# Two-layer graph attention network with edge features over windowed destination sums

A Trainium2 kernel in raw Bass, and a series of changes to it. Each change is traced through the code, then its result is given.

The kernel builds padded edge tables, then runs a node stage and an edge stage for each of two layers, and a final stage that divides, adds the skip input and stores. An edge stage walks 116 superblocks of 1792 edges, and each engine runs its own list of stages, whose leads say how many superblocks ahead of the current cycle a stage works. The sync engine loads indices, destinations and edge attributes into rings of four slots, GpSimd gathers node rows, the vector engine computes scores, scans and one-hot masks, the scalar engine takes exponentials and evacuates sums, and the tensor engine adds messages into windows of 64 destinations in PSUM. Nothing but counting semaphores orders the engines within a stage, so the stage functions wait for counts that are computed from their superblock or window number.

## The inputs

The reference program's inputs, by name, type and shape:

~~~text
x: float32 [6250, 256]
src: int32 [206250]
dst: int32 [206250]
edge_attr_2: float32 [206250, 2]
edge_attr_64: float32 [206250, 64]
L0_gnn_W_w: float32 [256, 256]
L0_gnn_We_w: float32 [64, 256]
L0_gnn_a_src: float32 [8, 32]
L0_gnn_a_dst: float32 [8, 32]
L0_gnn_a_edge: float32 [8, 32]
L1_gnn_W_forward: float32 [64, 256]
L1_gnn_W_reverse: float32 [64, 256]
L1_gnn_attn_forward: float32 [1, 4, 64]
~~~

## The kernel

This version passes the check below. Parts that the changes do not touch are left out, as marked.

~~~python
from contextlib import ExitStack
import concourse.bass as bass
from concourse import mybir
F32 = mybir.dt.float32
I32 = mybir.dt.int32
BF16 = mybir.dt.bfloat16
ALU = mybir.AluOpType
ACT = mybir.ActivationFunctionType
AX_X = mybir.AxisListType.X
P = 128
N = 6250
E = 206250
D = 256
EF = 64
EPS = 1e-5
H0, F0 = 8, 32
H1, F1 = 4, 64
RING = 4
J = 14
SB = P * J
KSB = -(-E // SB)
KSB += -KSB % RING
FRONT = KSB * SB - E
assert 0 < FRONT < SB
W = D + 8
W1 = 2 * F1 + 2 * H1
WIN = 64
MAX_WINDOWS = KSB + N // WIN + 1
NROWS = 6400
TILES = N // P
LAST0 = N - P
BIG = 1.0e30
NO_NODE = -1.0
def ge(eng, sem, value):
    if not isinstance(value, int) or value > 0:
        eng.wait_ge(sem, value)
def bc(ap, shape, *axes):
    for a in axes:
        ap = ap.unsqueeze(a)
    return ap.to_broadcast(shape)
class Chain:
    def __init__(self, eng, sem):
        self.eng, self.sem, self.base, self.n = eng, sem, 0, 0
    def start(self, base):
        self.base, self.n = base, 0
    def done(self, ins):
        self.n += 1
        ins.then_inc(self.sem, 1)
        return self.n
    def after(self, n=None):
        ge(self.eng, self.sem, self.base + (self.n if n is None else n))
def bank(nc, ctx, name, shape):
    size = 1
    for n in shape[1:]:
        size *= n
    whole = ctx.enter_context(nc.psum_tensor(name, [P, -(-size // 512) * 512], F32))
# ... lines 57 to 66 left out
def edge_tables(nc, src, dst, dst_f, src_pad, acc, adst, keep):
    with ExitStack() as ctx:
        def sb(name, shape, dt=F32):
            return ctx.enter_context(nc.sbuf_tensor(name, shape, dt))
        def sem(name):
            return ctx.enter_context(nc.semaphore(name))
        R = 125
# ... lines 74 to 86 left out
        ends_ps = ctx.enter_context(nc.psum_tensor("et_ends_ps", [P, 2 * KSB], F32))
# ... lines 88 to 98 left out
        def _(sp):
            sp.dma_start(edges[:], dst.rearrange("(p e) -> p e", p=R)).then_inc(s_dst, 16)
            sp.wait_ge(s_set, 1)
            with nc.allow_non_contiguous_dma(reason="one element per superblock"):
                body = dst[SB - FRONT:E]
                sp.dma_start(ends_i[:, 1:KSB], body.rearrange("(k e) -> k e", e=SB)[:, 0:1]
                             .rearrange("k e -> e k")).then_inc(s_ends, 16)
                sp.dma_start(ends_i[:, KSB + 1:2 * KSB], body.rearrange("(k e) -> k e", e=SB)[:, SB - 1:SB]
                             .rearrange("k e -> e k")).then_inc(s_ends, 16)
            sp.dma_start(ends_i[:, KSB:KSB + 1], dst[SB - FRONT - 1:SB - FRONT].unsqueeze(0)).then_inc(s_ends, 16)
            sp.dma_start(src_pad[FRONT:FRONT + E].rearrange("(p e) -> p e", p=R),
                         src.rearrange("(p e) -> p e", p=R)).then_inc(s_out, 16)
            sp.wait_ge(s_pads, 4)
            sp.dma_start(src_pad[0:FRONT].unsqueeze(0), pad_i[:]).then_inc(s_out, 16)
            sp.dma_start(dst_f[0:FRONT + 1].unsqueeze(0), pad_f[:]).then_inc(s_out, 16)
            sp.dma_start(dst_f[FRONT + 1 + E:FRONT + 1 + E + J + 1].unsqueeze(0), pad_f[:, 0:J + 1]).then_inc(s_out, 16)
            n_out = 4
            for a in acc:
                sp.dma_start(a.rearrange("(p r) c -> p r c", p=P),
                             bc(zero[:], [P, NROWS // P, W], 1)).then_inc(s_out, 16)
                n_out += 1
            sp.dma_start(adst[N:NROWS, :].rearrange("(p r) c -> p (r c)", p=50), zero_bf[0:50, :]).then_inc(s_out, 16)
            sp.wait_ge(s_float, 1)
            sp.dma_start(dst_f[FRONT + 1:FRONT + 1 + E].rearrange("(p e) -> p e", p=R), edges_f[:]).then_inc(s_out, 16)
            n_out += 2
            sp.wait_ge(s_out, 16 * n_out)
        @block.gpsimd
        def _(pool):
            nc.gpsimd.iota(rowid[:], pattern=[[0, 1]], base=0, channel_multiplier=1,
                           allow_small_or_imprecise_dtypes=True).then_inc(s_rowid, 1)
        @block.vector
        def _(dve):
# ... lines 131 to 150 left out
            step.after()
            step.done(nc.vector.tensor_scalar(span_f[:, KSB:2 * KSB], span_f[:, 0:KSB], 1.0, None, ALU.add))
            step.after()
            step.done(nc.vector.tensor_tensor_scan(span_f[:, 0:KSB], ones[:], span_f[:, KSB:2 * KSB], 0.0,
# ... lines 155 to 166 left out
        def _(pe):
            pe.wait_ge(s_dve, 5)
            nc.tensor.matmul(ends_ps[:], ones_row[:], ends_f[:], start=True, stop=True).then_inc(s_bc, 1)
def over_tiles(eng, stages):
    lags = max(lag for lag, _ in stages)
    assert lags <= RING
    def step(u, s):
        for lag, fn in stages:
            t = u - lag
            if not isinstance(u, int):
                fn(t, (s - lag) % RING, t * P)
            elif 0 <= t <= TILES:
# ... lines 179 to 187 left out
def use_of(t, s):
    return t // RING + 1 if isinstance(t, int) else (t - s) // RING + 1
def node_stage(nc, layer, x, acc0, x1, table, adst, weights, keep):
    second = layer == 1
    cols = W + H0 if not second else W1
    width = W if not second else W1
    tag = f"n{layer}_"
    CH = TILES // 4
    with ExitStack() as ctx:
        def sb(name, shape, dt=F32):
            return ctx.enter_context(nc.sbuf_tensor(tag + name, shape, dt))
        def sem(name):
            return ctx.enter_context(nc.semaphore(tag + name))
        def ps(name, shape):
            return bank(nc, ctx, tag + name, shape)
# ... lines 203 to 216 left out
        w_ps = ps("w_ps", [P, 512])
        if not second:
            w_in = sb("w_in", [P, 2, D])
            a_row = sb("a_row", [P, 3, D])
# ... lines 221 to 248 left out
        s_st = [sem(f"stored{s}") for s in range(RING)]
        if not second:
            s_split = sem("split_steps")
            s_parts = sem("parts_ready")
# ... lines 253 to 262 left out
        STORES = 1 if second else 2
        def tiles_of(a, n):
            return a[n * CH * P:(n + 1) * CH * P, :].rearrange("(t p) c -> p t c", p=P)
        @block.sync
        def _(sp):
            for n in range(4):
                sp.dma_start(xs[:, n * CH:(n + 1) * CH, :], tiles_of(x, n)).then_inc(s_x[n], 16)
            sp.dma_start(xs[:, TILES, :], x[LAST0:N, :]).then_inc(s_x[4], 16)
            if not second:
                sp.dma_start(w_in[:], weights["W"].rearrange("(c p) n -> p c n", p=P)).then_inc(s_w, 16)
                for n, a in enumerate(("a_src", "a_dst", "a_edge")):
                    sp.dma_start(a_row[:, n, :], bc(weights[a].rearrange("h f -> (h f)"), [P, D], 0)).then_inc(s_w, 16)
                for half in range(2):
                    sp.dma_start(we[EF * half:EF * half + EF, :], weights["We"]).then_inc(s_w, 16)
            else:
                sp.dma_start(w_in[:, 0, :], weights["Wf"]).then_inc(s_w, 16)
                sp.dma_start(w_in[:, 1, :], weights["Wr"]).then_inc(s_w, 16)
                with nc.allow_non_contiguous_dma(reason="256 weights, turned"):
                    sp.dma_start(a_row[:], weights["attn"][0].rearrange("h f -> f h")).then_inc(s_w, 16)
                def load(t, s, r0):
                    ge(sp, s_low, t - RING + 1)
                    sp.dma_start(sums[s][:], acc0[bass.ds(r0, P), :]).then_inc(s_sums[s], 16)
                over_tiles(sp, [(0, load)])
                sp.wait_ge(s_new, TILES + 1)
                for n in range(4):
                    sp.dma_start(tiles_of(x1, n), xs[:, n * CH:(n + 1) * CH, :]).then_inc(s_x1, 16)
                sp.wait_ge(s_x1, 64)
                sp.dma_start(x1[LAST0:N, :], xs[:, TILES, :]).then_inc(s_x1, 16)
                sp.wait_ge(s_x1, 80)
        @block.gpsimd
        def _(pool):
            make_identity(nc, pool, ident, s_id)
        @block.vector
        def _(dve):
            V = nc.vector
            stat_c = Chain(dve, s_stat)
            def statistics(t, s):
# ... lines 300 to 306 left out
                c.done(V.tensor_copy(mean[:, bass.ds(t, 1)], mv[b][:, 0:1]))
                V.tensor_scalar(var_eps[:, bass.ds(t, 1)], mv[b][:, 1:2], EPS, None, ALU.add).then_inc(s_var, 1)
            if not second:
                for n in range(4):
                    dve.wait_ge(s_x[n], 16)
# ... lines 312 to 316 left out
            else:
                agg_c, upd_c = Chain(dve, s_agg), Chain(dve, s_upd)
                heads = lambda ap: ap.rearrange("p (h f) -> p h f", h=H0)
                def divide(t, s, r0):
                    c = agg_c
                    c.start(3 * t)
                    dve.wait_ge(s_sums[s], 16 * use_of(t, s))
                    c.done(V.tensor_scalar(den[:, 0:H0], sums[s][:, D:D + H0], 1e-30, None, ALU.max))
                    c.after()
                    c.done(V.reciprocal(den[:, H0:2 * H0], den[:, 0:H0]))
# ... lines 327 to 329 left out
                    c.after()
                    V.tensor_scalar(low[s][:], agg[s][:], 0.0, None, ALU.min).then_inc(s_low, 1)
                def update(t, s, r0):
                    c, xt = upd_c, xs[:, bass.ds(t, 1), :].rearrange("p o d -> p (o d)")
# ... lines 334 to 346 left out
            step = Chain(dve, s_wdve)
            if not second:
                dve.wait_ge(s_w, 96)
                step.done(V.memset(keep["edge_w"][:], 0.0))
# ... lines 351 to 371 left out
            def normalize(t, s, r0):
                ge(dve, s_hTp, t - RING + 1)
                V.tensor_scalar(h[s][:], xs[:, bass.ds(t, 1), :].rearrange("p o d -> p (o d)"), mean[:, bass.ds(t, 1)],
                                rstd[:, bass.ds(t, 1)], ALU.subtract, ALU.mult).then_inc(s_h, 1)
# ... lines 376 to 393 left out
        def _(pe):
            pe.wait_ge(s_id, 2)
            if second:
                pe.wait_ge(s_w, 48)
                for c in range(2):
                    cs = slice(c * P, (c + 1) * P)
                    o = c * W1
                    for n in range(2):
                        nc.tensor.transpose(w_ps[:, o + n * F1:o + (n + 1) * F1], w_in[:, n, cs], ident[0:F1, 0:F1])
                        last = nc.tensor.matmul(w_ps[:, o + 2 * F1 + n * H1:o + 2 * F1 + (n + 1) * H1],
                                                w_in[:, n, cs], a_row[:], start=True, stop=True)
                    last.then_inc(s_wps, 1)
            pe.wait_ge(s_rhs, 3)
            def turn(t, s, r0):
                pe.wait_ge(s_h, t + 1)
                ge(pe, s_hT, t - 1)
                for c in range(2):
                    last = nc.tensor.transpose(hT_ps[s % 2][:, c, :], h[s][:, c * P:(c + 1) * P], ident[:])
                last.then_inc(s_hTp, 1)
            def product(t, s, r0):
                pe.wait_ge(s_hT, t + 1)
                ge(pe, s_row, t - 1)
                for c in range(2):
                    last = nc.tensor.matmul(row_ps[s % 2], hT[s][:, c, :], rhs[:, c, :], start=(c == 0), stop=(c == 1))
                last.then_inc(s_rowp, 1)
            over_tiles(pe, [(0, turn), (1, product)])
        @block.scalar
        def _(act):
            if second:
                def low_exps(t, s, r0):
                    act.wait_ge(s_low, t + 1)
                    ge(act, s_new, t - RING + 1)
                    nc.scalar.activation(low_exp[s][:], low[s][:], ACT.Exp).then_inc(s_exp, 1)
                over_tiles(act, [(0, low_exps)])
            act.wait_ge(s_var, TILES + 1)
            nc.scalar.activation(std[:], var_eps[:], ACT.Sqrt).then_inc(s_std, 1)
            def relu(t, s, r0):
                act.wait_ge(s_hTp, t + 1)
                ge(act, s_rowp, t - RING + 1)
                nc.scalar.activation(hT[s][:], hT_ps[s % 2], ACT.Relu).then_inc(s_hT, 1)
            def copy_row(t, s, r0):
                act.wait_ge(s_rowp, t + 1)
                ge(act, s_st[s], 16 * STORES * (use_of(t, s) - 1))
                nc.scalar.copy(row[s][:], row_ps[s % 2]).then_inc(s_row, 1)
            def store(t, s, r0):
                if isinstance(t, int) and t == TILES:
                    act.wait_ge(s_st[(TILES - 1) % RING], 16 * STORES * use_of(TILES - 1, (TILES - 1) % RING))
                act.wait_ge(s_row, t + 1)
                act.dma_start(table[bass.ds(r0, P), :], row[s][:, 0:width]).then_inc(s_st[s], 16)
                if not second:
                    act.wait_ge(s_parts, t + 1)
                    act.dma_start(adst[bass.ds(r0, P), :], parts[s][:]).then_inc(s_st[s], 16)
            over_tiles(act, [(0, relu), (1, copy_row), (3, store)])
            for s in range(RING):
                act.wait_ge(s_st[s], 16 * STORES * (-(-(TILES + 1 - s) // RING)))
def edge_stage(nc, layer, table, dst_f, src_pad, attr, adst, acc, keep, gmax, rings):
    first_layer = layer == 0
    H = H0 if first_layer else H1
    TW = W if first_layer else W1
    HJ = H * J
    AF = EF if first_layer else 2
    tag = f"e{layer}_"
    with ExitStack() as ctx:
        def sb(name, shape, dt=F32):
            return ctx.enter_context(nc.sbuf_tensor(tag + name, shape, dt))
        def sem(name):
            return ctx.enter_context(nc.semaphore(tag + name))
        def ps(name, shape):
            return bank(nc, ctx, tag + name, shape)
# ... lines 463 to 500 left out
        carry_ps = ps("carry_ps", [1, W])
        if first_layer:
            old = sb("old", [P, H])
            both = sb("both", [P, 2, H, J])
# ... lines 505 to 530 left out
        s_pool_setup = sem("pool_setup")
        s_idx, s_dwin, s_att, s_rows = rings
        s_go = sem("slot_granted")
        s_gate = sem("gate")
# ... lines 535 to 550 left out
        s_stored = sem("stored")
        if first_layer:
            s_dstbc = [sem(f"dst_bc_in{b}") for b in range(2)]
            s_adw = sem("adst_win_in")
# ... lines 555 to 568 left out
        SCAN = 11 if first_layer else 17
        MAX = 13 if first_layer else 6
        FRESH = 2 if first_layer else 3
        def over_superblocks(eng, stages):
            def cycle(u, s):
                for lead, fn in stages:
                    if not isinstance(u, int) or 0 <= u + lead < KSB:
                        fn(u + lead, (s + lead) % RING)
            for u in range(-max(lead for lead, _ in stages), RING):
                cycle(u, u % RING)
            with eng.Fori(1, KSB // RING - 1) as i:
                for s in range(RING):
                    cycle(RING * i + s, s)
            for u in range(KSB - RING, KSB):
                cycle(u, u % RING)
        def use(k, s, ring):
            before = 0 if first_layer else KSB // ring
            return before + (k // ring + 1 if isinstance(k, int) else (k - s) // ring + 1)
        def att_landed(k, s):
            return 16 * use(k, s, RING) + (16 * (layer + 1) if s == 0 else 0)
        def window_bounds(eng, k):
            lo = eng.value_load(keep["win_i"][0:1, bass.ds(k, 1)], min_val=0, max_val=MAX_WINDOWS)
            hi = eng.value_load(keep["win_i"][0:1, bass.ds(k + 1, 1)], min_val=1, max_val=MAX_WINDOWS)
            return lo, hi
        def window_row(eng, base, w, lo):
            return nc.s_assert_within(eng.snap(base + (w - lo) * WIN), 0, NROWS - WIN, skip_runtime_bounds_check_because=
                                      "a window begins at most WIN after its superblock's last destination")
        @block.sync
        def _(sp):
            def load(k, s):
                n = use(k, s, RING)
                e0 = SB * k
                ge(sp, s_rows[s], 16 * J * (n - 1))
                sp.dma_start(idx[s][:], src_pad[bass.ds(e0, SB)].rearrange("(p j) -> p j", p=P)).then_inc(s_idx[s], 16)
                ge(sp, s_scan, (k - RING + 1) * SCAN)
                sp.dma_start(dwin[s][:, 0:J], dst_f[bass.ds(e0, SB)].rearrange("(p j) -> p j", p=P))\
                  .then_inc(s_dwin[s], 16)
                sp.dma_start(dwin[s][:, J:J + 2], dst_f[bass.ds(e0 + J, SB)].rearrange("(p j) -> p j", p=P)[:, 0:2])\
                  .then_inc(s_dwin[s], 16)
                ge(sp, s_att_used, k - RING + 1)
                if isinstance(k, int) and k == 0:
                    p0, j0 = FRONT // J, FRONT % J
                    part = J - j0
                    sp.wait_ge(s_setup, 1)
                    sp.dma_start(att[s][p0:p0 + 1, j0:J, :], attr[0:part, :].unsqueeze(0)).then_inc(s_att[s], 16)
                    sp.dma_start(att[s][p0 + 1:P, :, :], attr[part:SB - FRONT, :].rearrange("(p j) c -> p j c", j=J))\
                      .then_inc(s_att[s], 16)
                else:
                    sp.dma_start(att[s][:], attr[bass.ds(e0 - FRONT, SB), :].rearrange("(p j) c -> p j c", j=J))\
                      .then_inc(s_att[s], 16)
            def load_dst_bc(k, s):
                ge(sp, s_dstbc_used, k - 1)
                b = s % 2
                sp.dma_start(dst_bc[b][:], bc(dst_f[bass.ds(SB * k + 1, SB)], [WIN, SB], 0)).then_inc(s_dstbc[b], 16)
            def first_adst(k, s):
                base = sp.value_load(keep["base_i"][0:1, bass.ds(k, 1)], min_val=0, max_val=N - 1)
                lo, _ = window_bounds(sp, k)
                if not isinstance(k, int) or k > 0:
                    sp.wait_ge(s_adw, (lo + k) * 16)
                sp.dma_start(adst_win[:], adst[bass.ds(base, WIN), :]).then_inc(s_adw, 16)
            def next_adst(k, s):
                base = sp.value_load(keep["base_i"][0:1, bass.ds(k, 1)], min_val=0, max_val=N - 1)
                lo, hi = window_bounds(sp, k)
                with sp.Fori(lo, hi) as w:
                    row = window_row(sp, base, w + 1, lo)
                    sp.wait_ge(s_adw, (w + (k + 1)) * 16)
                    sp.sem_inc(s_gate, 1)
                    sp.wait_ge(s_spread, w + 1)
                    sp.dma_start(adst_win[:], adst[bass.ds(row, WIN), :]).then_inc(s_adw, 16)
            over_superblocks(sp, [(RING, load)] + (
                [(RING, load_dst_bc), (RING - 1, next_adst), (RING, first_adst)] if first_layer else []))
            if first_layer:
                _, hi = window_bounds(sp, KSB - 1)
                sp.wait_ge(s_adw, (hi + KSB) * 16)
                sp.sem_inc(s_gate, 1)
        @block.gpsimd
        def _(pool):
            make_identity(nc, pool, ident, s_pool_setup)
            nc.gpsimd.iota(iota[:], pattern=[[1, WIN]], base=0, channel_multiplier=0,
                           allow_small_or_imprecise_dtypes=True).then_inc(s_pool_setup, 1)
            nc.gpsimd.iota(rowid[:], pattern=[[0, 1]], base=0, channel_multiplier=1,
                           allow_small_or_imprecise_dtypes=True).then_inc(s_pool_setup, 1)
            def gather(k, s):
                pool.wait_ge(s_idx[s], 16 * use(k, s, RING))
                ge(pool, s_msg, k - RING + 1)
                pool.sem_inc(s_go, 1)
                for j in range(J):
                    pool.indirect_dma_start(rows[s][:, j, :], None, table[:, :],
                                            bass.IndirectOffsetOnAxis(ap=idx[s][:, j:j + 1], axis=0))\
                        .then_inc(s_rows[s], 16)
            over_superblocks(pool, [(0, gather)])
            if not first_layer:
                pool.wait_ge(s_scan, KSB * SCAN)
                nc.gpsimd.partition_all_reduce(gmax[:], keep["gmax_part"][:], P, bass.bass_isa.ReduceOp.max)\
                    .then_inc(s_go, 1)
                pool.wait_ge(s_go, KSB + 1)
        @block.vector
        def _(dve):
            V = nc.vector
# ... lines 668 to 677 left out
            def scores_and_scans(k, s):
# ... lines 679 to 681 left out
                dve.wait_ge(s_dwin[s], 32 * n)
                if not first_layer:
                    ge(dve, s_fresh, FRESH * (k - 1) + 1)
                c.done(V.tensor_scalar(drel[s][:], dw[:, 0:J + 1], keep["base_f"][:, bass.ds(k, 1)], None, ALU.subtract))
                c.done(V.tensor_copy(last_rel[s][:], keep["last_rel"][:, bass.ds(k, 1)]))
                c.done(V.tensor_scalar(headmask[:], dw[:, 1:J + 1], dw[:, 0:1], -BIG, ALU.not_equal, ALU.mult))
# ... lines 688 to 690 left out
                c.done(V.tensor_scalar(link[:, 0:HJ].rearrange("p (h j) -> p h j", h=H)[:, :, 1:J],
                                       bc(cut[:, 1:J], [P, H, J - 1], 1), -BIG, None, ALU.mult))
                c.done(V.tensor_copy(edge_links[:, 0, :], headmask[:, J - 1:J].to_broadcast([P, H])))
                c.done(V.tensor_copy(edge_links[:, 1, :], tailmask[:, 0:1].to_broadcast([P, H])))
                ge(dve, s_z, 2 * k)
                dve.wait_ge(s_rows[s], 16 * J * n)
                if first_layer:
                    dve.wait_ge(s_edge_score, k + 1)
                    c.done(V.tensor_tensor(score[:], rows[s][:, :, D:D + H].rearrange("p j h -> p h j"),
                                           edge_score[b][:].rearrange("p j h -> p h j"), ALU.add))
                else:
                    dve.wait_ge(s_att[s], att_landed(k, s))
                    up = rows[s][:, :, 2 * F1:2 * F1 + 2 * H1].rearrange("p j (d h) -> p d h j", d=2)
                    c.done(V.tensor_tensor(t0[:], up[:, 0], bc(att[s][:, :, 0], hj, 1), ALU.mult))
# ... lines 705 to 709 left out
                c.after()
                if not first_layer:
                    if isinstance(k, int) and k == 0:
                        c.done(V.tensor_scalar(t0[:, 0, :], dw[:, 1:J + 1], NO_NODE, -BIG, ALU.is_equal, ALU.mult))
                        c.after()
# ... lines 715 to 739 left out
            def maxima(k, s):
                b, c = s % 2, high
                c.start(k * MAX)
                c.n = 2
                if first_layer:
                    dve.wait_ge(s_node_score, k + 1)
                    part = lambda q: node_parts[b][:, :, q * H:(q + 1) * H].rearrange("p j h -> p h j")
# ... lines 747 to 749 left out
                c.done(V.tensor_tensor(from_next[:], bc(tailmask[:], hj, 1), bc(back_ps[:, 1, :], hj, 2), ALU.add))
                if first_layer:
                    c.after(3)
                    c.done(V.tensor_tensor(node_score[:], node_two[:], part(2), ALU.add))
# ... lines 754 to 779 left out
            def products(k, s):
# ... lines 781 to 783 left out
                heads = m[:, :, 0:D].rearrange("p j (h f) -> p j h f", h=H)
                if first_layer:
                    V.tensor_tensor(heads, rows[s][:, :, 0:D].rearrange("p j (h f) -> p j h f", h=H),
                                    bc(m[:, :, D:D + H], [P, J, H, F0], 3), ALU.mult).then_inc(s_msg, 1)
# ... lines 788 to 795 left out
            def carry_on(k, s):
                if isinstance(k, int) and k == 0:
                    V.memset(carry[:, 0:D], 0.0).then_inc(s_fresh, 1)
                    V.memset(carry[:, D:W], 0.0).then_inc(s_fresh, 1)
# ... lines 800 to 806 left out
            def onehots(s, ready):
                b = s % 2
                V.tensor_tensor(onehot[b][:], bc(iota[:], [P, J, WIN], 1), bc(drel[s][:, 1:J + 1], [P, J, WIN], 2),
                                ALU.is_equal).then_inc(ready, 1)
                V.tensor_scalar(onehot_carry[b][:], iota[0:1, :], drel[s][0:1, 0:1], None, ALU.is_equal)\
                    .then_inc(ready, 1)
                V.tensor_tensor(pick_last[b][:], rowid[0:WIN, :], last_rel[s][0:WIN, :], ALU.is_equal).then_inc(ready, 1)
            def first_onehots(k, s):
                onehots(s, s_hot)
            def next_onehots(k, s):
                lo, hi = window_bounds(dve, k)
                with dve.Fori(lo, hi) as w:
                    dve.wait_ge(s_carry, w + 2)
                    V.tensor_scalar(drel[s][:], drel[s][:], -float(WIN), None, ALU.add).then_inc(s_next_hot, 1)
                    V.tensor_scalar(last_rel[s][:], last_rel[s][:], -float(WIN), None, ALU.add).then_inc(s_next_hot, 1)
                    dve.wait_ge(s_next_hot, 5 * w + 3)
                    onehots(s, s_next_hot)
                    dve.wait_ge(s_next_hot, 5 * w + 6)
            def segment_maximum(k, s):
                V.tensor_tensor(msg[s % 2][:, :, D + H:W].rearrange("p j h -> p h j"), top[:],
                                bc(cut[:, 1:J + 1], hj, 1), ALU.mult).then_inc(s_fresh, 1)
            dve.sem_inc(s_next_hot, 1)
            over_superblocks(dve, [(1, maxima)] + ([] if first_layer else [(1, segment_maximum)]) + [
                (2, scores_and_scans), (1, first_onehots), (1, products), (0, next_onehots), (1, carry_on),
                (2, scans_across)])
        @block.scalar
        def _(act):
            def node_onehots(i, b):
                act.wait_ge(s_act, i * 3 + 1)
                nc.scalar.activation(dist[:], dst_bc[b][:], ACT.Abs, bias=minus_node[:, 0:1]).then_inc(s_act, 1)
                act.wait_ge(s_act, i * 3 + 2)
                nc.scalar.activation(node_hot[:], dist[:], ACT.Relu, bias=1.0, scale=-1.0).then_inc(s_node_hot, 1)
                act.wait_ge(s_node_hot, i + 1)
                act.sem_inc(s_act, 1)
            def first_node_onehots(k, s):
                lo, _ = window_bounds(act, k)
                i, b = act.snap(lo + k), s % 2
                nc.scalar.copy(minus_node[:], keep["minus_node"][0:WIN, bass.ds(k, 1)]).then_inc(s_act, 1)
                act.wait_ge(s_dstbc[b], 16 * use(k, b, 2))
                node_onehots(i, b)
            def next_node_onehots(k, s):
                lo, hi = window_bounds(act, k)
                with act.Fori(lo, hi) as w:
                    i = act.snap(w + (k + 1))
                    act.wait_ge(s_spread, w + 1)
                    nc.scalar.activation(minus_node[:], minus_node[:], ACT.Copy, bias=-float(WIN)).then_inc(s_act, 1)
                    node_onehots(i, s % 2)
                act.sem_inc(s_dstbc_used, 1)
            def copy_att(k, s):
                act.wait_ge(s_attp, k + 1)
                ge(act, s_ae, k)
                nc.scalar.copy(att_T[:], att_ps).then_inc(s_attT, 1)
            def copy_node_parts(k, s):
                ge(act, s_z, 2 * k - 2)
                act.wait_ge(s_ad, k + 1)
                nc.scalar.copy(node_parts[s % 2][:], ad_ps).then_inc(s_node_score, 1)
            def copy_edge_score(k, s):
                act.wait_ge(s_ae, k + 1)
                nc.scalar.copy(edge_score[s % 2][:], ae_ps).then_inc(s_edge_score, 1)
            def exps(k, s):
                act.wait_ge(s_z, 2 * k + 2)
                ge(act, s_fresh, FRESH * k)
                nc.scalar.activation(msg[s % 2][:, :, D:D + H].rearrange("p j h -> p h j"), z[:], ACT.Exp)\
                    .then_inc(s_exp, 1)
                nc.scalar.activation(fade[:], z_old[:], ACT.Exp).then_inc(s_exp, 1)
            def links(k, s):
                act.wait_ge(s_ends, k + 1)
                nc.scalar.copy(links_T[:], ends_ps[:, 2:4, :]).then_inc(s_links_T, 1)
            def directed(k, s):
                b = s % 2
                act.wait_ge(s_rows[s], 16 * J * use(k, s, RING))
                act.wait_ge(s_att[s], att_landed(k, s))
                ge(act, s_msg, k - 1)
                for j in range(J):
                    nc.scalar.activation(fwd_msg[b][:, j, :], rows[s][:, j, 0:F1], ACT.Copy,
                                         scale=att[s][:, j, 0:1]).then_inc(s_mix, 1)
                    nc.scalar.activation(rev_msg[b][:, j, :], rows[s][:, j, F1:2 * F1], ACT.Copy,
                                         scale=att[s][:, j, 1:2]).then_inc(s_mix, 1)
                act.wait_ge(s_mix, 2 * J * k + 2 * J)
                act.sem_inc(s_att_used, 1)
            def evacuate(k, s):
                base = act.value_load(keep["base_i"][0:1, bass.ds(k, 1)], min_val=0, max_val=N - 1)
                lo, hi = window_bounds(act, k)
                with act.Fori(lo, hi) as w:
                    row = window_row(act, base, w, lo)
                    act.wait_ge(s_mm, w + 1)
                    act.wait_ge(s_stored, 16 * w + 16)
                    act.wait_ge(s_carry, w + 1)
                    nc.scalar.copy(out_rows[:], sums_ps).then_inc(s_out, 1)
                    act.wait_ge(s_out, w + 1)
                    act.dma_start(acc[bass.ds(row, WIN), :], out_rows[:]).then_inc(s_stored, 16)
            act.sem_inc(s_stored, 16)
            over_superblocks(act, [(1, exps), (3, first_node_onehots) if first_layer else (2, directed),
                                   (0, evacuate), (2, links)] + (
                [(3, copy_att), (3, next_node_onehots), (3, copy_node_parts), (3, copy_edge_score)]
                if first_layer else []))
            _, hi = window_bounds(act, KSB - 1)
            act.wait_ge(s_stored, 16 * hi + 16)
            act.sem_inc(s_gate, 1)
        @block.tensor
        def _(pe):
            pe.wait_ge(s_pool_setup, 4)
            pe.wait_ge(s_dve_setup, 4)
            bounds = {}
            def sum_bounds(k, s):
                bounds["sum"] = window_bounds(pe, k)
            def turn_att(k, s):
                pe.wait_ge(s_att[s], att_landed(k, s))
                ge(pe, s_attT, k)
                for q in range(J // 2):
                    last = nc.tensor.transpose(att_ps[:, q, :], att[s][:, 2 * q:2 * q + 2, :].rearrange("p j c -> p (j c)"),
                                               ident[:])
                last.then_inc(s_attp, 1)
            def spread(k, s):
                flat = ad_ps.rearrange("p j h -> p (j h)")
                lo, hi = bounds.pop("spread", None) or window_bounds(pe, k)
                ge(pe, s_node_score, k)
                nc.tensor.matmul(flat, zero_row[:, 0:P], zero_row[:, 0:3 * HJ], start=True, stop=False,
                                 skip_group_check=True)
                with pe.Fori(lo, hi) as w:
                    pe.wait_ge(s_node_hot, w + (k + 1))
                    pe.wait_ge(s_adw, (w + (k + 1)) * 16)
                    hot = node_hot[:].rearrange("p (e j) -> p j e", j=J)
                    for j in range(J):
                        last = nc.tensor.matmul(ad_ps[:, j, :], hot[:, j, :], adst_win[:], start=False, stop=False,
                                                skip_group_check=True)
                    last.then_inc(s_spread, 1)
                nc.tensor.matmul(flat, zero_row[:, 0:P], zero_row[:, 0:3 * HJ], start=False, stop=True,
                                 skip_group_check=True).then_inc(s_ad, 1)
            def edge_scores(k, s):
                pe.wait_ge(s_attT, k + 1)
                ge(pe, s_edge_score, k)
                for q in range(J // 2):
                    last = nc.tensor.matmul(ae_ps[:, 2 * q:2 * q + 2, :].rearrange("p j h -> p (j h)"),
                                            att_T[:, q, :], edge_w[:], start=True, stop=True)
                last.then_inc(s_ae, 1)
                pe.sem_inc(s_att_used, 1)
            def turn_ends(k, s):
                pe.wait_ge(s_scan, (k + 1) * SCAN)
                nc.tensor.transpose(ends_ps[:, 0, :], fwd[:, :, J - 1], ident[:])
                nc.tensor.transpose(ends_ps[:, 1, :], bwd[:, :, 0], ident[:])
                nc.tensor.transpose(ends_ps[:, 2, :], edge_links[:, 0, :], ident[:])
                nc.tensor.transpose(ends_ps[:, 3, :], edge_links[:, 1, :], ident[:]).then_inc(s_ends, 1)
            def turn_back(k, s):
                pe.wait_ge(s_T, 2 * k + 2)
                pe.sem_inc(s_gate, 1)
                nc.tensor.transpose(back_ps[:, 0, :], fwd_T[:, 0:P], ident[0:H, 0:H])
                nc.tensor.transpose(back_ps[:, 1, :], bwd_T[:, 1:P + 1], ident[0:H, 0:H]).then_inc(s_back, 1)
            def sum_windows(k, s):
                b = s % 2
                lo, hi = bounds["sum"]
                with pe.Fori(lo, hi) as w:
                    pe.wait_ge(s_msg, k + 1)
                    pe.wait_ge(s_hot, 3 * k + 3)
                    pe.wait_ge(s_next_hot, 5 * w + 1)
                    for j in range(J):
                        nc.tensor.matmul(sums_ps, onehot[b][:, j, :], msg[b][:, j, :], start=(j == 0), stop=False)
                    pe.wait_ge(s_fresh, FRESH * k + FRESH)
                    pe.sem_inc(s_gate, 1)
                    nc.tensor.matmul(sums_ps, onehot_carry[b][:], carry[:], start=False, stop=True).then_inc(s_mm, 1)
                    if first_layer and (not isinstance(k, int) or k + 3 < KSB):
                        bounds["spread"] = window_bounds(pe, k + 3)
                    pe.wait_ge(s_out, w + 1)
                    pe.sem_inc(s_gate, 1)
                    nc.tensor.matmul(carry_ps, pick_last[b][:], out_rows[:], start=True, stop=True).then_inc(s_carry, 1)
            pe.sem_inc(s_carry, 1)
            over_superblocks(pe, [(0, sum_bounds), (1, turn_back), (0, sum_windows), (2, turn_ends)] + (
                [(3, turn_att), (3, spread), (3, edge_scores)] if first_layer else []))
def final_stage(nc, x1, acc, gmax, out):
    with ExitStack() as ctx:
        def sb(name, shape, dt=F32):
            return ctx.enter_context(nc.sbuf_tensor("f_" + name, shape, dt))
        def sem(name):
            return ctx.enter_context(nc.semaphore("f_" + name))
        x_in = [sb(f"x{s}", [P, D]) for s in range(RING)]
        sums = [sb(f"sums{s}", [P, W]) for s in range(RING)]
        y = [sb(f"y{s}", [P, D]) for s in range(RING)]
        gap = [sb(f"gap{s}", [P, H1]) for s in range(RING)]
        gap_exp = [sb(f"gap_exp{s}", [P, H1]) for s in range(RING)]
        den = sb("den", [P, 2 * H1])
        agg = sb("agg", [P, D])
        s_in = [sem(f"in{s}") for s in range(RING)]
        s_gap = sem("gap_ready")
        s_exp = sem("exp_ready")
        s_dve = sem("steps")
        s_y = sem("y_ready")
        s_st = [sem(f"stored{s}") for s in range(RING)]
        block = ctx.enter_context(nc.Block())
        @block.sync
        def _(sp):
            def load(t, s, r0):
                ge(sp, s_y, t - RING + 1)
                sp.dma_start(x_in[s][:], x1[bass.ds(r0, P), :]).then_inc(s_in[s], 16)
                sp.dma_start(sums[s][:], acc[bass.ds(r0, P), :]).then_inc(s_in[s], 16)
            over_tiles(sp, [(0, load)])
        @block.vector
        def _(dve):
            c = Chain(dve, s_dve)
            heads = lambda ap: ap.rearrange("p (h f) -> p h f", h=H1)
            def gaps(t, s, r0):
                dve.wait_ge(s_in[s], 32 * use_of(t, s))
                nc.vector.tensor_tensor(gap[s][:], gmax[:], sums[s][:, D + H1:W], ALU.subtract).then_inc(s_gap, 1)
            def add(t, s, r0):
                c.start(3 * t)
                dve.wait_ge(s_exp, t + 1)
                c.done(nc.vector.scalar_tensor_tensor(den[:, 0:H1], gap_exp[s][:], 1e-10, sums[s][:, D:D + H1],
                                                      ALU.mult, ALU.add))
                c.after()
                c.done(nc.vector.reciprocal(den[:, H1:2 * H1], den[:, 0:H1]))
                c.after()
                c.done(nc.vector.tensor_tensor(heads(agg[:]), heads(sums[s][:, 0:D]),
                                               bc(den[:, H1:2 * H1], [P, H1, F1], 2), ALU.mult))
                c.after()
                ge(dve, s_st[s], 16 * (use_of(t, s) - 1))
                nc.vector.tensor_tensor(y[s][:], agg[:], x_in[s][:], ALU.add).then_inc(s_y, 1)
            over_tiles(dve, [(0, gaps), (1, add)])
        @block.scalar
        def _(act):
            def gap_exps(t, s, r0):
                act.wait_ge(s_gap, t + 1)
                ge(act, s_y, t - RING + 1)
                nc.scalar.activation(gap_exp[s][:], gap[s][:], ACT.Exp).then_inc(s_exp, 1)
            def store(t, s, r0):
                act.wait_ge(s_y, t + 1)
                if isinstance(t, int) and t == TILES:
                    act.wait_ge(s_st[(TILES - 1) % RING], 16 * use_of(TILES - 1, (TILES - 1) % RING))
                act.dma_start(out[bass.ds(r0, P), :], y[s][:]).then_inc(s_st[s], 16)
            over_tiles(act, [(0, gap_exps), (2, store)])
            for s in range(RING):
                act.wait_ge(s_st[s], 16 * (-(-(TILES + 1 - s) // RING)))
def gnn_kernel(nc, x, src, dst, edge_attr_2, edge_attr_64, W_w, We_w, a_src, a_dst, a_edge, W_forward, W_reverse,
               attn_forward, out):
    table0 = nc.dram_tensor("table0", [N, W], F32).ap()
    table1 = nc.dram_tensor("table1", [N, W1], F32).ap()
    adst = nc.dram_tensor("adst", [NROWS, 3 * H0], BF16).ap()
    acc0 = nc.dram_tensor("acc0", [NROWS, W], F32).ap()
    acc1 = nc.dram_tensor("acc1", [NROWS, W], F32).ap()
    x1 = nc.dram_tensor("x1", [N, D], F32).ap()
    dst_f = nc.dram_tensor("dst_f", [KSB * SB + J + 2], F32).ap()
    src_pad = nc.dram_tensor("src_pad", [KSB * SB], I32).ap()
    with ExitStack() as ctx:
        def sb(name, shape, dt=F32):
            return ctx.enter_context(nc.sbuf_tensor(name, shape, dt))
# ... lines 1050 to 1056 left out
        rings = [[ctx.enter_context(nc.semaphore(f"{name}_in{s}")) for s in range(RING)]
                 for name in ("idx", "dwin", "att", "rows")]
        edge_tables(nc, src, dst, dst_f, src_pad, (acc0, acc1), adst, keep)
        node_stage(nc, 0, x, None, None, table0, adst,
                   {"W": W_w, "We": We_w, "a_src": a_src, "a_dst": a_dst, "a_edge": a_edge}, keep)
        edge_stage(nc, 0, table0, dst_f, src_pad, edge_attr_64, adst, acc0, keep, gmax, rings)
        node_stage(nc, 1, x, acc0, x1, table1, None, {"Wf": W_forward, "Wr": W_reverse, "attn": attn_forward}, keep)
        edge_stage(nc, 1, table1, dst_f, src_pad, edge_attr_2, None, acc1, keep, gmax, rings)
        final_stage(nc, x1, acc1, gmax, out)
_INS = ['x', 'src', 'dst', 'edge_attr_2', 'edge_attr_64', 'L0_gnn_W_w', 'L0_gnn_We_w', 'L0_gnn_a_src', 'L0_gnn_a_dst',
        'L0_gnn_a_edge', 'L1_gnn_W_forward', 'L1_gnn_W_reverse', 'L1_gnn_attn_forward']
_OUTS = [((6250, 256), 'float32')]
def kernel(**inputs):
# ... lines 1070 to 1075 left out
    for name in _INS:
        a = _np.ascontiguousarray(inputs[name])
        arrays[f"in_{name}_dram"] = a
        args.append(nc.dram_tensor(f"in_{name}_dram", a.shape, _mybir.dt.from_np(a.dtype), kind="ExternalInput").ap())
    for i, (shape, dtype) in enumerate(_OUTS):
        dt = _mybir.dt.from_np(_np.dtype(dtype))
        args.append(nc.dram_tensor(f"out_{i}_dram", shape, dt, kind="ExternalOutput").ap())
# ... lines 1083 to 1087 left out
~~~

## The check

Each version is built for the chip and then run in the instruction-level simulator with its race detector on. The run must end, and the outputs must be finite and agree with the reference within bounds. A version can fail by a data race (a PSUM bank conflict among them), a semaphore race, a deadlock, NaN or inf, wrong values, a read of memory that it has not written, or a refusal by the build. The simulator fills memory that was never written with NaN and refuses most reads of bytes that still belong to an earlier tile.

## Change 1, to the kernel above

This one passes the check and is taken as given; a later change starts from it.

~~~diff
--- before.py
+++ after.py
@@ -875,7 +875,6 @@
             def directed(k, s):
                 b = s % 2
                 act.wait_ge(s_rows[s], 16 * J * use(k, s, RING))
-                act.wait_ge(s_att[s], att_landed(k, s))
                 ge(act, s_msg, k - 1)
                 for j in range(J):
                     nc.scalar.activation(fwd_msg[b][:, j, :], rows[s][:, j, 0:F1], ACT.Copy,
@@ -896,10 +895,10 @@
                     act.wait_ge(s_out, w + 1)
                     act.dma_start(acc[bass.ds(row, WIN), :], out_rows[:]).then_inc(s_stored, 16)
             act.sem_inc(s_stored, 16)
-            over_superblocks(act, [(1, exps), (3, first_node_onehots) if first_layer else (2, directed),
-                                   (0, evacuate), (2, links)] + (
+            over_superblocks(act, [(1, exps)] + ([(3, first_node_onehots)] if first_layer else []) + [
+                (0, evacuate), (2, links)] + (
                 [(3, copy_att), (3, next_node_onehots), (3, copy_node_parts), (3, copy_edge_score)]
-                if first_layer else []))
+                if first_layer else [(2, directed)]))
             _, hi = window_bounds(act, KSB - 1)
             act.wait_ge(s_stored, 16 * hi + 16)
             act.sem_inc(s_gate, 1)
@@ -907,9 +906,6 @@
         def _(pe):
             pe.wait_ge(s_pool_setup, 4)
             pe.wait_ge(s_dve_setup, 4)
-            bounds = {}
-            def sum_bounds(k, s):
-                bounds["sum"] = window_bounds(pe, k)
             def turn_att(k, s):
                 pe.wait_ge(s_att[s], att_landed(k, s))
                 ge(pe, s_attT, k)
@@ -919,7 +915,7 @@
                 last.then_inc(s_attp, 1)
             def spread(k, s):
                 flat = ad_ps.rearrange("p j h -> p (j h)")
-                lo, hi = bounds.pop("spread", None) or window_bounds(pe, k)
+                lo, hi = window_bounds(pe, k)
                 ge(pe, s_node_score, k)
                 nc.tensor.matmul(flat, zero_row[:, 0:P], zero_row[:, 0:3 * HJ], start=True, stop=False,
                                  skip_group_check=True)
@@ -954,7 +950,7 @@
                 nc.tensor.transpose(back_ps[:, 1, :], bwd_T[:, 1:P + 1], ident[0:H, 0:H]).then_inc(s_back, 1)
             def sum_windows(k, s):
                 b = s % 2
-                lo, hi = bounds["sum"]
+                lo, hi = window_bounds(pe, k)
                 with pe.Fori(lo, hi) as w:
                     pe.wait_ge(s_msg, k + 1)
                     pe.wait_ge(s_hot, 3 * k + 3)
@@ -964,14 +960,12 @@
                     pe.wait_ge(s_fresh, FRESH * k + FRESH)
                     pe.sem_inc(s_gate, 1)
                     nc.tensor.matmul(sums_ps, onehot_carry[b][:], carry[:], start=False, stop=True).then_inc(s_mm, 1)
-                    if first_layer and (not isinstance(k, int) or k + 3 < KSB):
-                        bounds["spread"] = window_bounds(pe, k + 3)
                     pe.wait_ge(s_out, w + 1)
                     pe.sem_inc(s_gate, 1)
                     nc.tensor.matmul(carry_ps, pick_last[b][:], out_rows[:], start=True, stop=True).then_inc(s_carry, 1)
             pe.sem_inc(s_carry, 1)
-            over_superblocks(pe, [(0, sum_bounds), (1, turn_back), (0, sum_windows), (2, turn_ends)] + (
-                [(3, turn_att), (3, spread), (3, edge_scores)] if first_layer else []))
+            over_superblocks(pe, [(0, sum_windows), (2, turn_ends)] + (
+                [(3, turn_att), (3, spread), (3, edge_scores), (2, turn_back)] if first_layer else [(2, turn_back)]))
 def final_stage(nc, x1, acc, gmax, out):
     with ExitStack() as ctx:
         def sb(name, shape, dt=F32):
~~~

## Change 2, on top of change 1

This one passes the check and is taken as given; a later change starts from it.

~~~diff
--- before.py
+++ after.py
@@ -875,6 +875,7 @@
             def directed(k, s):
                 b = s % 2
                 act.wait_ge(s_rows[s], 16 * J * use(k, s, RING))
+                act.wait_ge(s_att[s], att_landed(k, s))
                 ge(act, s_msg, k - 1)
                 for j in range(J):
                     nc.scalar.activation(fwd_msg[b][:, j, :], rows[s][:, j, 0:F1], ACT.Copy,
@@ -906,6 +907,9 @@
         def _(pe):
             pe.wait_ge(s_pool_setup, 4)
             pe.wait_ge(s_dve_setup, 4)
+            bounds = {}
+            def sum_bounds(k, s):
+                bounds["sum"] = window_bounds(pe, k)
             def turn_att(k, s):
                 pe.wait_ge(s_att[s], att_landed(k, s))
                 ge(pe, s_attT, k)
~~~

## Change 3, to the kernel above

~~~diff
--- before.py
+++ after.py
@@ -910,6 +910,8 @@
             bounds = {}
             def sum_bounds(k, s):
                 bounds["sum"] = window_bounds(pe, k)
+            def spread_bounds(k, s):
+                bounds["spread"] = window_bounds(pe, k)
             def turn_att(k, s):
                 pe.wait_ge(s_att[s], att_landed(k, s))
                 ge(pe, s_attT, k)
@@ -919,7 +921,7 @@
                 last.then_inc(s_attp, 1)
             def spread(k, s):
                 flat = ad_ps.rearrange("p j h -> p (j h)")
-                lo, hi = bounds.pop("spread", None) or window_bounds(pe, k)
+                lo, hi = bounds["spread"]
                 ge(pe, s_node_score, k)
                 nc.tensor.matmul(flat, zero_row[:, 0:P], zero_row[:, 0:3 * HJ], start=True, stop=False,
                                  skip_group_check=True)
@@ -964,13 +966,12 @@
                     pe.wait_ge(s_fresh, FRESH * k + FRESH)
                     pe.sem_inc(s_gate, 1)
                     nc.tensor.matmul(sums_ps, onehot_carry[b][:], carry[:], start=False, stop=True).then_inc(s_mm, 1)
-                    if first_layer and (not isinstance(k, int) or k + 3 < KSB):
-                        bounds["spread"] = window_bounds(pe, k + 3)
                     pe.wait_ge(s_out, w + 1)
                     pe.sem_inc(s_gate, 1)
                     nc.tensor.matmul(carry_ps, pick_last[b][:], out_rows[:], start=True, stop=True).then_inc(s_carry, 1)
             pe.sem_inc(s_carry, 1)
-            over_superblocks(pe, [(0, sum_bounds), (1, turn_back), (0, sum_windows), (2, turn_ends)] + (
+            over_superblocks(pe, ([(3, spread_bounds)] if first_layer else []) + [
+                (0, sum_bounds), (1, turn_back), (0, sum_windows), (2, turn_ends)] + (
                 [(3, turn_att), (3, spread), (3, edge_scores)] if first_layer else []))
 def final_stage(nc, x1, acc, gmax, out):
     with ExitStack() as ctx:
~~~

The change reads the bounds for `spread` in a new `spread_bounds` stage at the head of the tensor engine's cycle, instead of inside the window loop of `sum_windows`. Two things are to be checked: whether `bounds["spread"]` holds the pair for the superblock of every `spread` call, prologue and tail included, and whether those register values survive the `sum_windows` loop until `spread` uses them.

`spread_bounds` and `spread` both have lead 3, so the guard `0 <= u + lead < KSB` admits them in the same cycles with the same `k`. The first is u = -3 with `k` = 0. In the loop, u = 4 to 111, each of the four traced cycles stores its pair before its `spread` takes it. In the tail u = 112 gives `k` = 115, and u = 113 to 115 run neither. In the second layer neither is listed. Every `spread` finds the pair of its own superblock.

Between the two stages stand `sum_bounds`, `turn_back`, `sum_windows`, `turn_ends` and `turn_att`. Of these only `sum_bounds` calls `window_bounds`. Each `value_load` returns its own value: one call makes `lo` and `hi`, and `pe.Fori(lo, hi)` uses both. The loop of `sum_windows` advances `w` and holds only waits, increments and matmuls once the inner read is gone. The pair is loaded and consumed inside one cycle, so it crosses no back edge of the superblock loop, and `spread` counts the same windows against `s_node_hot`, `s_adw` and `s_spread`.

Verdict: it passes the check.

Result: the version passed the check.

## Change 4, on top of change 3

~~~diff
--- before.py
+++ after.py
@@ -875,7 +875,6 @@
             def directed(k, s):
                 b = s % 2
                 act.wait_ge(s_rows[s], 16 * J * use(k, s, RING))
-                act.wait_ge(s_att[s], att_landed(k, s))
                 ge(act, s_msg, k - 1)
                 for j in range(J):
                     nc.scalar.activation(fwd_msg[b][:, j, :], rows[s][:, j, 0:F1], ACT.Copy,
~~~

The change removes the wait on `s_att[s]` from `directed`, which keeps its place ahead of `evacuate` and `links` in the scalar engine's cycle. Two things are to be checked: whether another wait that the scalar engine has passed by then orders the loads of `att[s]` before `directed` reads it, and whether the `s_att_used` increment still follows every read of `att[s]`.

The second layer's scalar list is `exps` at lead 1, `directed` at 2, `evacuate` at 0, `links` at 2. In its first cycle, u = -2, `exps` and `evacuate` are out of range, so `directed(0)` comes first, behind only `act.sem_inc(s_stored, 16)` in this block. Its remaining waits are `s_rows[0]` at 224·30 = 6720 and `ge(act, s_msg, k - 1)`, which emits nothing for a negative value.

`gather(0)` raises `s_rows[0]` after waiting for `s_idx[0]`. In `load(0)` the sync engine issues the `idx` transfer first, and only later reaches `sp.wait_ge(s_setup, 1)` and the two transfers into `att[0]`. These cover only partitions 115 to 127, since `p0` is 115. All rows can be gathered while `s_setup` is still 0. The activation with `scale=att[s][:, j, 0:1]` then reads 128 partitions of `att[0]`, ordered neither after the setup nor after the transfers. `links(0)`, whose `s_ends` wait would reach `scores_and_scans(0)`, stands behind it.

`s_att_used` is sound: it follows `s_mix` at 28(k+1), after all 28 activations. The read of `att[0]` is the race.

Verdict: it fails with a data race.

Result: the version failed with a data race.

~~~text
RaceCondition: Single-core race (core 0)
READ(e1_att0) without proper synchronization with prior op WRITE(e1_att0) which is DVE instruction #5600, but this READ is only synchronized with DVE instructions through #5595.
Prior Instruction I-9393 : DVE Memset out=[dt.float32@e1_att0_set:[[28, 128], [1, 28]]] mode=Const constant=0  update:S[e1_setup]++1
Current Instruction I-10792 : ACT Activation wait:S[rows_in0]>=6720 out=[dt.float32@e1_fwd_msg0_set:[[896, 128], [1, 64]]] in=[dt.float32@e1_rows0_set:[[1904, 128], [1, 64]], 0, dt.float32@e1_att0_set:[[28, 128], [1, 1]], 0] func=ActivationFunctionType.Copy  update:S[e1_fwd_rev_ready]++1
~~~

## Change 5, on top of change 2

~~~diff
--- before.py
+++ after.py
@@ -875,7 +875,6 @@
             def directed(k, s):
                 b = s % 2
                 act.wait_ge(s_rows[s], 16 * J * use(k, s, RING))
-                act.wait_ge(s_att[s], att_landed(k, s))
                 ge(act, s_msg, k - 1)
                 for j in range(J):
                     nc.scalar.activation(fwd_msg[b][:, j, :], rows[s][:, j, 0:F1], ACT.Copy,
@@ -910,6 +909,8 @@
             bounds = {}
             def sum_bounds(k, s):
                 bounds["sum"] = window_bounds(pe, k)
+            def spread_bounds(k, s):
+                bounds["spread"] = window_bounds(pe, k)
             def turn_att(k, s):
                 pe.wait_ge(s_att[s], att_landed(k, s))
                 ge(pe, s_attT, k)
~~~

The change removes the `s_att[s]` wait from `directed`, which runs after `links` in the scalar engine's cycle, and defines a `spread_bounds` function that no stage list names. Two things are to be checked: whether the waits ahead of `directed` order the loads of `att[s]` for superblock `k` before its reads, and whether `spread` still takes its bounds from its own `window_bounds` call.

The scalar list for the second layer ends with `links` and then `directed`, both at lead 2, so both handle the same `k` in one cycle. `links(k)` waits for `s_ends` at `k + 1`. The increment that makes it so is on the last transpose of `turn_ends(k)`, issued after `pe.wait_ge(s_scan, (k + 1) * SCAN)`, with `SCAN` 17 here. `scores_and_scans(k)` multiplies by `att[s][:, :, 0]` in a counted step behind `dve.wait_ge(s_att[s], att_landed(k, s))`. So the count 17(k+1) implies that the vector engine saw the full load, for `k` = 0 both transfers and the `s_setup` wait ahead of them. The chain loads, `s_att`, `s_scan`, `s_ends` ends on the scalar engine before `directed(k)` issues. `load(k+4)` cannot overwrite early: it waits for `s_att_used` at `k + 1`, raised after all 28 activations.

The tensor list names `sum_windows`, `turn_ends`, `turn_att`, `spread`, `edge_scores` and `turn_back`. `spread_bounds` is never called and `bounds` stays empty. `spread` runs `lo, hi = window_bounds(pe, k)`, so it takes its own superblock's pair.

Verdict: it passes the check.

Result: the version passed the check.

## Change 6, to the kernel above

~~~diff
--- before.py
+++ after.py
@@ -896,10 +896,10 @@
                     act.wait_ge(s_out, w + 1)
                     act.dma_start(acc[bass.ds(row, WIN), :], out_rows[:]).then_inc(s_stored, 16)
             act.sem_inc(s_stored, 16)
-            over_superblocks(act, [(1, exps), (3, first_node_onehots) if first_layer else (2, directed),
-                                   (0, evacuate), (2, links)] + (
+            over_superblocks(act, [(1, exps)] + ([(3, first_node_onehots)] if first_layer else []) + [
+                (0, evacuate), (2, links)] + (
                 [(3, copy_att), (3, next_node_onehots), (3, copy_node_parts), (3, copy_edge_score)]
-                if first_layer else []))
+                if first_layer else [(2, directed)]))
             _, hi = window_bounds(act, KSB - 1)
             act.wait_ge(s_stored, 16 * hi + 16)
             act.sem_inc(s_gate, 1)
~~~

The change moves `directed` from second place to last in the scalar engine's second-layer cycle, behind `evacuate` and `links`, and leaves its waits as they are. Two things are to be checked: whether no wait in `evacuate` or `links` depends on the `directed` call now behind it, and whether `s_mix` and `s_att_used` still advance in time for `products` and `load`.

In cycle u the scalar engine now runs `exps(u+1)`, `evacuate(u)`, `links(u+2)`, `directed(u+2)`. `evacuate(u)` needs `sum_windows(u)`, which waits for `s_msg` at u+1, `s_hot`, `s_next_hot` and `s_fresh`. Its later windows need `next_onehots(u)`, which the vector engine runs after `products(u+1)`. That can require `directed(u+1)`, and this closed the previous scalar cycle. `links(u+2)` needs `turn_ends(u+2)`, hence `scores_and_scans(u+2)`, which the vector list places before `products(u+1)` and which itself reads `rows` and `att`, not `fwd_msg`. Neither wait reaches `directed(u+2)`.

`directed(k)` has lead 2 and `products(k)` lead 1, so the 28 increments of `s_mix` for `k` belong to the cycle before their use. Of the scalar work that `products(k)` needs, `exps(k)` comes later, in the next scalar cycle, and it waits for `s_z` from `maxima(k)`, ahead of `products(k)`. `load(k)` waits for `s_att_used` at k-3, thus `directed(k-4)` in scalar cycle k-6, which touches no superblock above k-4. The `s_att[s]` wait still precedes the reads, so both counts advance.

Verdict: it passes the check.

Result: the version passed the check.

## Change 7, to the kernel above

~~~diff
--- before.py
+++ after.py
@@ -964,8 +964,6 @@
                     pe.wait_ge(s_fresh, FRESH * k + FRESH)
                     pe.sem_inc(s_gate, 1)
                     nc.tensor.matmul(sums_ps, onehot_carry[b][:], carry[:], start=False, stop=True).then_inc(s_mm, 1)
-                    if first_layer and (not isinstance(k, int) or k + 3 < KSB):
-                        bounds["spread"] = window_bounds(pe, k + 3)
                     pe.wait_ge(s_out, w + 1)
                     pe.sem_inc(s_gate, 1)
                     nc.tensor.matmul(carry_ps, pick_last[b][:], out_rows[:], start=True, stop=True).then_inc(s_carry, 1)
~~~

The change deletes the early read of the bounds for superblock `k + 3` from the window loop of `sum_windows`, so `bounds` never receives a `"spread"` entry. Two things are to be checked: whether `spread` reads the bounds of its own superblock on every call through the `window_bounds` fallback, and whether that read, now after `sum_windows`, leaves every wait between `spread` and the other engines satisfiable.

`spread` runs `lo, hi = bounds.pop("spread", None) or window_bounds(pe, k)`. The deleted line was the one store under that key, so `pop` gives `None` on every call and `window_bounds(pe, k)` reads columns `k` and `k + 1` of `win_i`. The call receives `u + 3` as `k`, in the prologue from u = -3, in the loop, and in the tail up to `k` = 115. Each call gets its own superblock's pair.

The two loads touch no semaphore. The tensor order stays `sum_windows(u)`, `turn_ends(u+2)`, `turn_att(u+3)`, `spread(u+3)`, and the scalar order `evacuate(u)`, `links(u+2)`, `copy_att(u+3)`, `next_node_onehots(u+3)` matches it. With `k` for u+3, `first_node_onehots` brings `s_node_hot` to lo+k+1 and `first_adst` brings `s_adw` to 16(lo+k+1), exactly what window `lo` asks. Each window's `s_spread` at w+1 releases one more of both, for window w+1. The trip count hi-lo equals that of `next_node_onehots` and `next_adst`, so every wait is met.

Verdict: it passes the check.

Result: the version passed the check.

## Change 8, on top of change 3

~~~diff
--- before.py
+++ after.py
@@ -875,7 +875,6 @@
             def directed(k, s):
                 b = s % 2
                 act.wait_ge(s_rows[s], 16 * J * use(k, s, RING))
-                act.wait_ge(s_att[s], att_landed(k, s))
                 ge(act, s_msg, k - 1)
                 for j in range(J):
                     nc.scalar.activation(fwd_msg[b][:, j, :], rows[s][:, j, 0:F1], ACT.Copy,
@@ -956,7 +955,7 @@
                 nc.tensor.transpose(back_ps[:, 1, :], bwd_T[:, 1:P + 1], ident[0:H, 0:H]).then_inc(s_back, 1)
             def sum_windows(k, s):
                 b = s % 2
-                lo, hi = bounds["sum"]
+                lo, hi = window_bounds(pe, k)
                 with pe.Fori(lo, hi) as w:
                     pe.wait_ge(s_msg, k + 1)
                     pe.wait_ge(s_hot, 3 * k + 3)
~~~

The change removes the `s_att[s]` wait from `directed` and makes `sum_windows` call `window_bounds` itself, while `sum_bounds` still runs as a stage. Two things are to be checked: whether `sum_windows` loops over the same windows with the registers it now loads, and whether a wait that the scalar engine has already passed orders the loads of `att[s]` before `directed` reads it.

`sum_bounds` and `sum_windows` both have lead 0, so they get the same `k` in the same cycle, and both read columns `k` and `k + 1` of `win_i`. The pair now loaded in `sum_windows` has the same values as the stored one, which goes unused. `pe.Fori(lo, hi)` runs the same windows, and the pair held for `spread` is a separate value. This place holds.

In the second layer `directed` stands second in the scalar list, before `evacuate` and `links`. At u = -2 neither `exps` nor `evacuate` runs, so `directed(0)` has behind it no wait in this block. It waits for `s_rows[0]` at 16·14·30 = 6720; its `s_msg` value is -1 and emits no wait. Those rows come from `gather(0)`, released by `s_idx[0]`. `load(0)` issues the `idx` transfer before `sp.wait_ge(s_setup, 1)` and before either transfer into `att[0]`. The gather can complete with `s_setup` at 0 and `s_att[0]` unmoved, and the activation with `scale=att[s][:, j, 0:1]` then reads `att[0]` unordered with the setup and with the load: a data race.

Verdict: it fails with a data race.

Result: the version failed with a data race.

~~~text
RaceCondition: Single-core race (core 0)
READ(e1_att0) without proper synchronization with prior op WRITE(e1_att0) which is DVE instruction #5600, but this READ is only synchronized with DVE instructions through #5595.
Prior Instruction I-9609 : DVE Memset out=[dt.float32@e1_att0_set:[[28, 128], [1, 28]]] mode=Const constant=0  update:S[e1_setup]++1
Current Instruction I-11008 : ACT Activation wait:S[rows_in0]>=6720 out=[dt.float32@e1_fwd_msg0_set:[[896, 128], [1, 64]]] in=[dt.float32@e1_rows0_set:[[1904, 128], [1, 64]], 0, dt.float32@e1_att0_set:[[28, 128], [1, 1]], 0] func=ActivationFunctionType.Copy  update:S[e1_fwd_rev_ready]++1
~~~
